# A change to a kernel

A Trainium2 kernel in raw Bass. Each change is traced through the code before it is run; then its result is given, and at the end why.

## The inputs

From the reference program:

~~~python
kernel_name = 'mk_seq_preln_d1_jaxref_r8_1b1e2f'
_drawn_inputs = setup_inputs
def setup_inputs(seed: int=0):
    np.random.seed(seed)
    _w = jnp.asarray
    def _L0_attn_setup():
        import jax, jax.numpy as jnp
        import numpy as np
        B, T, D = (2, 256, 128)
        H = 16
        HD = D // H
        key = jax.random.key(seed)
        ks = jax.random.split(key, 6)
        s = D ** (-0.5)
        x = jax.random.normal(ks[0], (B, T, D), dtype=jnp.float32)
        Wq = jax.random.normal(ks[1], (D, D), dtype=jnp.float32) * s
        Wk = jax.random.normal(ks[2], (D, D), dtype=jnp.float32) * s
        Wv = jax.random.normal(ks[3], (D, D), dtype=jnp.float32) * s
        Wo = jax.random.normal(ks[4], (D, D), dtype=jnp.float32) * s
        bo = jnp.zeros((D,), dtype=jnp.float32)
        return {'x': x, 'Wq': Wq, 'Wk': Wk, 'Wv': Wv, 'Wo': Wo, 'bo': bo}
    _L0_attn_in = _L0_attn_setup()
    def _L0_ffn_setup():
        import jax, jax.numpy as jnp
        import numpy as np
        TEMPERATURE = 1.0
        TOPK = 2
        key = jax.random.key(seed)
        ks = jax.random.split(key, 6)
        S, B, H, F, E = (256, 4, 128, 512, 8)
        x = jax.random.normal(ks[0], (S, B, H), dtype=jnp.float32)
        gate_w = jax.random.normal(ks[1], (E, H), dtype=jnp.float32) * (1.0 / np.sqrt(H))
        w1 = jax.random.normal(ks[2], (E, H, F), dtype=jnp.float32) * (1.0 / np.sqrt(H))
        b1 = jnp.zeros((E, F), dtype=jnp.float32)
        w2 = jax.random.normal(ks[3], (E, F, H), dtype=jnp.float32) * (1.0 / np.sqrt(F))
        b2 = jnp.zeros((E, H), dtype=jnp.float32)
        return {'x': x, 'gate_w': gate_w, 'w1': w1, 'b1': b1, 'w2': w2, 'b2': b2}
    _L0_ffn_in = _L0_ffn_setup()
    _d = {'L0_attn_x': _L0_attn_in['x'], 'L0_attn_Wq': _L0_attn_in['Wq'], 'L0_attn_Wk': _L0_attn_in['Wk'], 'L0_attn_Wv': _L0_attn_in['Wv'], 'L0_attn_Wo': _L0_attn_in['Wo'], 'L0_attn_bo': _L0_attn_in['bo'], 'L0_ffn_gate_w': _L0_ffn_in['gate_w'], 'L0_ffn_w1': _L0_ffn_in['w1'], 'L0_ffn_b1': _L0_ffn_in['b1'], 'L0_ffn_w2': _L0_ffn_in['w2'], 'L0_ffn_b2': _L0_ffn_in['b2']}
    _x0 = _d['L0_attn_x']
    _d['L0_attn_x'] = jax.random.normal(jax.random.fold_in(jax.random.key(seed), 1), (8, 512, 128), dtype=_x0.dtype)
    del _x0
    return _d
def setup_inputs(seed=0):
    import zlib
    import numpy as np
    out = dict(_drawn_inputs(seed))
    spreads = {'L0_attn_bo': (0.0, 0.1), 'L0_ffn_b1': (0.0, 0.274), 'L0_ffn_b2': (0.0, 0.1)}
    factors = {}
    for name, (base, spread) in spreads.items():
        noise = np.random.default_rng([zlib.crc32(name.encode()), seed]).standard_normal(out[name].shape)
        drawn = base * np.exp(spread * noise) if base else spread * noise
        out[name] = jnp.asarray(drawn.astype(out[name].dtype))
    for name, factor in factors.items():
        out[name] = (out[name] * factor).astype(out[name].dtype)
    return out
~~~

## The kernel

This version passes the check below. Parts that the changes do not touch are left out, as marked.

~~~python
from contextlib import ExitStack
import concourse.bass as bass
from concourse import mybir
F32 = mybir.dt.float32
BF16 = mybir.dt.bfloat16
U32 = mybir.dt.uint32
I32 = mybir.dt.int32
ALU = mybir.AluOpType
ACT = mybir.ActivationFunctionType
AX_X = mybir.AxisListType.X
P = 128
BATCH, T, D = 8, 512, 128
HEADS = 16
HD = D // HEADS
CH = T // P
TILES = BATCH * CH
GROUPS = 4
GH = HEADS // GROUPS
STEPS = BATCH * GROUPS
# ... lines 20 to 29 left out
E, F, TOPK = 8, 512, 2
FC = F // P
HALVES = 2
HTILES = TILES // HALVES
# ... lines 34 to 39 stand in the diff
DIGITS = ROUND + 3
SLOTS_UP = ROUNDS * ROUND + DIGITS
STATIC0 = BATCH // 2 + 1
STATS = (STATIC0, 0)
RSTD = (STATIC0, 1)
TURN = {(STATIC0, 2): (0, 1), (STATIC0, 3): (2, 3)}
GATE = (STATIC0 + 1, 1)
PICK = ((STATIC0 + 1, 2), (STATIC0 + 1, 3))
COUNT = (STATIC0 + 1, 3)
ROUTE = ((STATIC0 + 2, 0), (STATIC0 + 2, 1))
WEIGHTS = (STATIC0 + 2, 2)
EARLY = (BATCH - 1) * CH
SCORE_TASKS = (
    [[(3, h, 0)] for h in range(GH)]
    + [[(2, h, 0), (0, h, 3 * P)] for h in range(GH)]
    + [[(1, h, 0), (1, h + 1, 2 * P)] for h in range(0, GH, 2)]
# ... lines 56 to 60 left out
PT_COLS = GH * 10 * P
def at_least(eng, sem, n):
    if not isinstance(n, int) or n > 0:
        eng.wait_ge(sem, n)
def there(i):
    return not isinstance(i, int) or i < SLOTS
def at(b, g, step):
    return isinstance(b, int) and divmod(b * GROUPS + g, GROUPS) == step
# ... lines 69 to 81 left out
def layer(nc, x, wq, wk, wv, wo, bo, gate_w, w1, b1, w2, b2, out):
    with ExitStack() as ctx:
        def sb(name, shape, dt=F32):
            return ctx.enter_context(nc.sbuf_tensor(name, shape, dt))
        def ps(name, shape):
            return ctx.enter_context(nc.psum_tensor(name, shape, F32))
        def sem(name):
            return ctx.enter_context(nc.semaphore(name))
        def sems(name, n):
            return [sem(f"{name}{i}") for i in range(n)]
        x_all = sb("x_all", [P, TILES, D])
        stats = sb("stats", [P, TILES, 6])
        mean = sb("mean", [P, TILES])
        rstd = sb("rstd", [P, TILES])
# ... lines 96 to 103 left out
        identf = sb("identf", [P, P])
# ... lines 105 to 107 left out
        xn = sb("xn", [P, 2, CH, D])
        xnT = sb("xnT", [P, 2, T])
        qrest = sb("qrest", [P, 2, T])
# ... lines 111 to 117 stand in the diff
        Qs = sb("Qs", [P, GROUPS, GH, T], BF16)
        Ks = sb("Ks", [P, GROUPS, GH, T], BF16)
        Vs = sb("Vs", [P, GROUPS, CH, GH, VW])
        PT = sb("PT", [P, PT_COLS])
# ... lines 122 to 125 left out
        Os = sb("Os", [P, 2, T])
# ... lines 127 to 129 left out
        w2_sb = sb("w2_sb", [P, E, FC, D])
        b2_b = sb("b2_b", [P, E * D])
        gate_rows = sb("gate_rows", [E, D])
# ... lines 133 to 139 stand in the diff
        cst = sb("cst", [P, E + HTILES + SLOTS_UP])
        back = cst[:, 0:E]
        starts = cst[:, E:E + HTILES]
# ... lines 143 to 146 left out
        rmax, rz = sb("rmax", [P, HTILES]), sb("rz", [P, HTILES])
        picks = sb("picks", [P, E, HTILES], BF16)
        tot, inc, pos, rank = (sb(n, [P, E, HTILES]) for n in ("tot", "inc", "pos", "rank"))
        need = sb("need", [P, E, HTILES])
# ... lines 151 to 171 stand in the diff
        psT = ps("psT", [P, 4, 512])
# ... lines 173 to 175 left out
        x_in, w_in, wo_in, gate_in = sems("x_in", BATCH), sem("w_in"), sem("wo_in"), sem("gate_in")
        wperm, consts, const_step = sem("wperm"), sem("consts"), sem("const_step")
        slots_set, rows_cleared = sem("slots_set"), sem("rows_cleared")
        ln = sem("ln")
        var_done, std_done = sem("var_done"), sem("std_done")
        xn_ready, xT_ready, xT_copied = sems("xn_ready", 2), sems("xT_ready", 2), sems("xT_copied", 2)
        qkv_ready, first_parts, rests, second_parts, v_copied = (
            sems(n, 2) for n in ("qkv_ready", "first_parts", "rests", "second_parts", "v_copied"))
        qsplit_done, ksplit_done = sems("qsplit_done", 2), sems("ksplit_done", 2)
        q_stored, k_stored = sems("q_stored", 2), sems("k_stored", 2)
        xb_done = sem("xb_done")
        qk_loaded, shift_loaded = sems("qk_loaded", GROUPS), sems("shift_loaded", GROUPS)
        v_loaded = sem("v_loaded")
        scores_ready, scores_used = sems("scores_ready", 2), sems("scores_used", 2)
        shift_step, shift_split = sem("shift_step"), sems("shift_split", 2)
        shiftT_ready, shiftT_copied = sem("shiftT_ready"), sem("shiftT_copied")
        prob_ready, prob_done, masked = sems("prob_ready", 2), sems("prob_done", 2), sem("masked")
        pv_done = sems("pv_done", CH)
        heads_copied, headsT_ready, rsum_done, normed = (sem(n) for n in ("heads_copied", "headsT_ready", "rsum_done", "normed"))
        attnT_ready, attnT_copied, o_ready, x2_done = (sem(n) for n in ("attnT_ready", "attnT_copied", "o_ready", "x2_done"))
        gate_padded = sem("gate_padded")
        out_done, pool_turn = sem("out_done"), sem("pool_turn")
        moe_in, smallT, smallT_copied = sem("moe_in"), sem("smallT"), sem("smallT_copied")
        zeros_set, xs_cleared = sem("zeros_set"), sem("xs_cleared")
        iotas, cst_done, sort_consts = sem("iotas"), sem("cst_done"), sem("sort_consts")
        xn2_ready, xn2T_ready, xn2T_copied, scoresT_ready, scoresT_copied, logits_ready, logits_kept = (
            sem(n) for n in ("xn2_ready", "xn2T_ready", "xn2T_copied", "scoresT_ready", "scoresT_copied",
                             "logits_ready", "logits_kept"))
# ... lines 204 to 212 stand in the diff
        CLEAR = 5
        CLEARS = HALVES * BATCH * 16
# ... lines 215 to 217 left out
        def turns_of(eng, body):
            repeat(eng, FULL, body)
            for k in range(FULL, ROUNDS):
                body(k)
        block = ctx.enter_context(nc.Block())
        @block.sync
        def _(sp):
            x_v = x.rearrange("b (c p) d -> b p c d", p=P)
            sp.dma_start(x_all[:, 0:CH, :], x_v[0]).then_inc(x_in[0], 16)
            for dst, src in ((wq_sb, wq), (wk_sb, wk), (wv_sb, wv)):
                sp.dma_start(dst[:, :], src).then_inc(w_in, 16)
            for b in range(1, BATCH):
                sp.dma_start(x_all[:, b * CH:(b + 1) * CH, :], x_v[b]).then_inc(x_in[b], 16)
# ... lines 231 to 243 left out
            def store_parts(pair, u):
                b = pair * 2 + u
                sp.wait_ge(qsplit_done[u], pair + 1)
# ... lines 247 to 249 left out
                sp.wait_ge(ksplit_done[u], pair + 1)
                sp.dma_start(k_dram[b].rearrange("i g r t -> (g r) i t"), kparts[:, u, :, :]).then_inc(k_stored[u], 16)
            store_parts(0, 0)
            store_parts(0, 1)
            sp.wait_ge(q_stored[0], Q_STORES)
            sp.wait_ge(k_stored[0], K_STORES)
            sp.wait_ge(slots_set, GROUPS)
            sp.wait_ge(rows_cleared, 2)
# ... lines 258 to 261 left out
            for u in range(2):
# ... lines 263 to 271 stand in the diff
                sp.wait_ge(shiftT_copied, s + 1)
                sp.dma_start(Qs[SHIFT0:SHIFT0 + SHIFTS, g, :, :],
                             shiftT[:, g % 2, :].unsqueeze(1).to_broadcast([SHIFTS, GH, T])).then_inc(shift_loaded[g], 16)
            def step(b, g, last):
# ... lines 276 to 278 left out
                if g == 0:
                    sp.dma_start(w1_sb[:, bass.ds(b, 1), :].rearrange("p a f -> p (a f)"), w1[b]).then_inc(moe_in, 16)
# ... lines 281 to 285 left out
                if not last:
                    sp.wait_ge(prob_ready[1], (s + 1) * (NPROB // 2))
                    load_qk(b + 1, g)
            load_shift(0, 0)
            with sp.Fori(0, BATCH - 1) as b:
                for g in range(GROUPS):
# ... lines 292 to 324 stand in the diff
            def own_wait():
                pool.sem_inc(pool_turn, 1)
            pool.memset(identf[:, :], 0.0).then_inc(const_step, 1)
# ... lines 328 to 331 left out
            for m in (identf, identb):
                pool.affine_select(out=m[:, :], in_=m[:, :], compare_op=ALU.not_equal, fill=1.0, base=0,
                                   pattern=[[-1, P]], channel_multiplier=1).then_inc(consts, 1)
            pool.affine_select(out=mask_qk[:, :], in_=mask_qk[:, :], compare_op=ALU.is_ge, fill=NEG, base=0,
                               pattern=[[-1, P]], channel_multiplier=1).then_inc(consts, 1)
            for i in range(PARTS):
                pool.affine_select(out=own[:, :], in_=own[:, :], compare_op=ALU.not_equal, fill=1.0,
                                   base=-(SHIFT0 + i * GH), pattern=[[-1, GH]], channel_multiplier=1)\
# ... lines 340 to 344 left out
            pool.memset(Vs[:, :, :, :, :], 0.0).then_inc(const_step, 1)
# ... lines 346 to 352 stand in the diff
            pool.memset(resets[:, :, 0:1], 0.0).then_inc(sort_consts, 1)
            pool.memset(onesb[:, :], 1.0).then_inc(sort_consts, 1)
            pool.memset(ones_e[:, :], 1.0).then_inc(sort_consts, 1)
# ... lines 356 to 361 stand in the diff
            def third_k(pair, u):
# ... lines 363 to 366 left out
            def body(pair):
                for u in range(2):
                    if is_batch(*near(pair, u, -1)):
                        third_k(*near(pair, u, -1))
                    pool.wait_ge(xn_ready[u], pair + 1)
                    xs = x_all[:, bass.ts(pair * 2 + u, CH), :]
                    pool.tensor_tensor(xs, xs, bo_b[:, :].unsqueeze(1).to_broadcast([P, CH, D]), ALU.add)\
                        .then_inc(xb_done, 1)
            over_pairs(pool, body)
            third_k(BATCH // 2 - 1, 1)
            def load_v(b, g):
                own_wait()
# ... lines 379 to 382 left out
            def mask(s, i):
                for slot in sorted({n % 2 for n, task in enumerate(PROB_TASKS) if task[0] == i}):
                    done = max(n // 2 for n, task in enumerate(PROB_TASKS) if task[0] == i and n % 2 == slot) + 1
                    pool.wait_ge(prob_done[slot], s * (NPROB // 2) + done)
                own_wait()
                cols = T - i * P
                square = PT[:, PT0[i]:PT0[i] + GH * cols].rearrange("p (h n) -> p h n", h=GH)[:, :, 0:P]
                pool.affine_select(out=square, in_=square, compare_op=ALU.is_ge, fill=0.0, base=0,
                                   pattern=[[0, GH], [1, P]], channel_multiplier=-1).then_inc(masked, 1)
            def split_shift(s, g):
# ... lines 393 to 395 left out
                own_wait()
# ... lines 397 to 401 left out
                own_wait()
                pool.tensor_copy(nparts[:, par, :, 1, :], nrest[:, par, :, :]).then_inc(shift_step, 1)
                pool.wait_ge(shift_step, s * 3 + 3)
                pool.tensor_tensor(nparts[:, par, :, 2, :], nrest[:, par, :, :], nparts[:, par, :, 1, :], ALU.subtract)\
                    .then_inc(shift_split[par], 1)
            def step(b, g, first, last):
                s = b * GROUPS + g
                mask(s, 0)
                if not (first and g == 0) and not (last and g > 0):
                    pool.wait_ge(pv_done[CH - 1], s)
                    load_v(b + (g + 3) // GROUPS, (g + 3) % GROUPS)
                for i in range(1, CH):
                    mask(s, i)
                if not (last and g >= 2):
                    split_shift(s + 2, (g + 2) % GROUPS)
            pool.wait_ge(const_step, 9)
# ... lines 418 to 426 left out
            with pool.Fori(1, BATCH - 1) as b:
                for g in range(GROUPS):
# ... lines 429 to 455 stand in the diff
            for g in range(GROUPS // 2):
                act.activation(Ks[96:128, g, :, :], own[96:128, :].unsqueeze(2).to_broadcast([32, GH, T]), ACT.Copy)\
                    .then_inc(slots_set, 1)
            def root(t0, t1, n):
                act.wait_ge(var_done, n)
                act.activation(rstd[:, t0:t1], lnt[:, 3, t0:t1], ACT.Sqrt).then_inc(std_done, 1)
            def copy_xn(pair, u):
                act.wait_ge(xT_ready[u], pair + 1)
                at_least(act, qkv_ready[u], pair)
                act.activation(xnT[:, u, :], psS[:, u, :], ACT.Copy).then_inc(xT_copied[u], 1)
# ... lines 466 to 471 left out
            def body(pair):
                for u in range(2):
                    if isinstance(pair, int) and (pair, u) == (0, 1):
                        root(2 * CH, TILES, 2)
                    if is_batch(*near(pair, u, 1)):
                        copy_xn(*near(pair, u, 1))
                    if is_batch(*near(pair, u, -1)):
                        round_rests(*near(pair, u, -1))
                    act.wait_ge(qkv_ready[u], pair + 1)
                    at_least(act, q_stored[u], pair * Q_STORES)
                    at_least(act, k_stored[u], pair * K_STORES)
                    act.activation(qparts[:, u, 0, :], psT[:, 2 * u, :], ACT.Copy, scale=SCALE)
                    act.activation(kparts[:, u, 0, :], psT[:, 2 * u + 1, :], ACT.Copy).then_inc(first_parts[u], 1)
                    act.activation(v_all[:, bass.ts(pair * 2 + u, CH), :].rearrange("p c d -> p (c d)"), ps_v[u][:, :], ACT.Copy)\
                        .then_inc(v_copied[u], 1)
# ... lines 487 to 492 left out
            def exps(s, n):
                i, h0, nh = PROB_TASKS[n]
                slot, cols = n % 2, T - i * P
# ... lines 496 to 530 left out
            def step(b, g, first, last):
# ... lines 532 to 536 left out
                if not (last and g == GROUPS - 1):
                    before = None if first and g == 0 else b - (1 if g == 0 else 0)
# ... lines 539 to 574 left out
            def moe(half):
                def copy_xs(k, u):
                    k = half * (EVEN, ODD)[u] + k
                    act.wait_ge(xs_turned[u], k + 1)
                    at_least(act, h_ready[u], k)
                    act.activation(xsT[:, u, :], psS[:, u, 0:P], ACT.Copy).then_inc(xsT_copied[u], 1)
                def relu(k, u, e):
                    k = half * (EVEN, ODD)[u] + k
                    act.wait_ge(h_ready[u], k + 1)
                    at_least(act, y_ready[u], k)
                    for c in range(FC // 2):
                        last = act.activation(hT[:, u, c * P:(c + 1) * P], psT[:, 2 * u, c * P:(c + 1) * P], ACT.Relu,
                                              bias=b1T[:, bass.ds(e * FC + c, 1)])
                    last.then_inc(relu_act[u], 1)
                for i in range(3):
                    copy_xs(i // 2, i % 2)
                relu(0, 0, experts(act, half, 0)[0])
                def body(k):
                    es = experts(act, half, k)
                    for n in range(ROUND):
                        i = k * ROUND + n
                        if there(i + 1):
                            relu(k * 2 + (n + 1) // 2, (n + 1) % 2, es[n + 1])
                        if there(i + 3):
                            copy_xs(k * 2 + (n + 3) // 2, (n + 3) % 2)
                turns_of(act, body)
# ... lines 601 to 603 left out
        def _(pe):
# ... lines 605 to 614 left out
            def body(pair):
                for u in range(2):
                    if is_batch(*near(pair, u, 1)):
                        turn_xn(*near(pair, u, 1))
                    pe.wait_ge(xT_copied[u], pair + 1)
                    at_least(pe, rests[u], pair)
                    at_least(pe, v_copied[u], pair)
                    pe.matmul(psT[:, 2 * u, :], wqp[:, :], xnT[:, u, :], start=True, stop=True)
                    pe.matmul(psT[:, 2 * u + 1, :], wkp[:, :], xnT[:, u, :], start=True, stop=True)
                    for c in range(CH):
                        last = pe.matmul(ps_v[u][:, c * P:(c + 1) * P], xnT[:, u, c * P:(c + 1) * P], wv_sb[:, :],
                                         start=True, stop=True)
                    last.then_inc(qkv_ready[u], 1)
# ... lines 628 to 637 left out
            def scores(s, b, g, a):
                slot = a % 2
# ... lines 640 to 648 left out
            def probs(s, b, g, n):
                i, h0, nh = PROB_TASKS[n]
                slot, cols = n % 2, T - i * P
# ... lines 652 to 654 left out
                for k in range(nh):
                    h = h0 + k
                    bank, c0 = (k, 0) if i < 2 else (k * cols // 512, k * cols % 512)
# ... lines 658 to 679 left out
            def turn_heads(s, g, copied):
# ... lines 681 to 685 left out
                last.then_inc(headsT_ready, 1)
# ... lines 687 to 696 left out
                last.then_inc(o_ready, 1)
# ... lines 698 to 704 stand in the diff
                for i, rows in enumerate(rowsT):
                    last = pe.matmul(bank[i * 32:(i + 1) * 32, :], gateT[:, :], rows, start=True, stop=True)
# ... lines 707 to 712 left out
            def count_rows(half):
# ... lines 714 to 716 left out
                pe.matmul(psM[:, E * HTILES:2 * E * HTILES], onesb[:, :], pk, start=True, stop=True).then_inc(ranks_ready, 1)
            def step(b, g, first, last):
# ... lines 719 to 721 left out
                before = not (first and g == 0)
# ... lines 723 to 802 left out
            pe.wait_ge(logits_kept, 2)
# ... lines 804 to 814 stand in the diff
                    pe.wait_ge(w1_copied[u], k + 1)
                    at_least(pe, relu_act[u], k)
                    at_least(pe, relu_dve[u], k)
                    for c in range(FC):
                        bank, c0 = 2 * u + c // (FC // 2), c % (FC // 2) * P
                        last = pe.matmul(psT[:, bank, c0:c0 + P], w1_t[:, u, c * P:(c + 1) * P], xsT[:, u, :],
                                         start=True, stop=True)
                    last.then_inc(h_ready[u], 1)
                def contract(k, u, e):
                    k = half * (EVEN, ODD)[u] + k
                    pe.wait_ge(relu_act[u], k + 1)
                    pe.wait_ge(relu_dve[u], k + 1)
                    at_least(pe, y_copied[u], k)
                    for c in range(FC):
                        last = pe.matmul(ps_v[u][:, 0:D], hT[:, u, c * P:(c + 1) * P],
                                         w2_sb[:, bass.ds(e, 1), c, :].rearrange("p a d -> p (a d)"),
# ... lines 831 to 837 stand in the diff
                    for n in range(ROUND):
                        i = k * ROUND + n
                        if there(i + 1):
                            expand(k * 2 + (n + 1) // 2, (n + 1) % 2)
# ... lines 842 to 848 stand in the diff
                moe(half)
        @block.vector
        def _(dve):
            links = [0]
            def link(ins):
                links[0] += 1
                ins.then_inc(ln, 1)
                dve.wait_ge(ln, links[0])
            def row_stats(t0, t1):
# ... lines 858 to 865 left out
                dve.scalar_tensor_tensor(var, both, 1.0 / D, sq, ALU.mult, ALU.add).then_inc(var_done, 1)
# ... lines 867 to 900 left out
            def body(pair):
                for u in range(2):
                    start = isinstance(pair, int) and (pair, u) == (0, 0)
                    if is_batch(*near(pair, u, 2)) and not start:
                        first_norm(*near(pair, u, 2))
                    if is_batch(*near(pair, u, -1)):
                        third_q(*near(pair, u, -1))
                    dve.wait_ge(first_parts[u], pair + 1)
                    at_least(dve, ksplit_done[u], pair)
                    dve.scalar_tensor_tensor(qrest[:, u, :], psT[:, 2 * u, :], SCALE, qparts[:, u, 0, :], ALU.mult, ALU.subtract)
                    dve.tensor_tensor(krest[:, u, :], psT[:, 2 * u + 1, :], kparts[:, u, 0, :], ALU.subtract)\
                        .then_inc(rests[u], 1)
                    if start:
                        invert(2 * CH, TILES, 2)
                        first_norm(1, 0)
# ... lines 916 to 924 stand in the diff
                    slot = a % 2
                    if a == 0:
                        at_least(dve, shift_split[par], b * 2 + g // 2)
                    dve.wait_ge(scores_ready[slot], s * (NSCORE // 2) + a // 2 + 1)
# ... lines 929 to 937 left out
                    last.then_inc(scores_used[slot], 1)
            def norm(s, b, g):
                dve.wait_ge(headsT_ready, s + 1)
# ... lines 941 to 946 left out
                dve.tensor_tensor(dst, o[:, :, :, 0:HD], rsum[:, :, :].unsqueeze(3).to_broadcast([P, CH, GH, HD]),
                                  ALU.mult).then_inc(normed, 1)
            def add_attention(b):
                dve.wait_ge(o_ready, b + 1)
                xs = x_all[:, bass.ts(b, CH), :]
                dve.tensor_tensor(xs, psM[:, :].rearrange("p (c d) -> p c d", c=CH), xs, ALU.add).then_inc(x2_done, 1)
            def batch_stats(b):
                dve.wait_ge(x2_done, b + 1)
                for c in range(CH):
                    t = b * CH + c
                    last = dve.bn_stats(stats[:, bass.ds(t, 1), :].rearrange("p a s -> p (a s)"), x_all[:, t, :])
# ... lines 958 to 964 stand in the diff
                dve.wait_ge(logits_ready, half + 1)
                dve.tensor_copy(lg[:, :, :].rearrange("p (b c) e -> p b c e", c=CH),
                                psM[:, :].rearrange("p (c b e) -> p b c e", c=CH, b=BATCH // HALVES)[:, :, :, 0:E])\
# ... lines 968 to 973 left out
            def pick_best(half):
                keep_logits(half)
                link(dve.tensor_reduce(rmax[:, :], lg[:, :, :], AX_X, ALU.max))
                dve.tensor_tensor(lg[:, :, :], lg[:, :, :], wide(rmax[:, :]), ALU.subtract).then_inc(lg_done, 1)
# ... lines 978 to 983 stand in the diff
                link(dve.tensor_tensor(rt[:, :, :], rest[:, :, :], wide(rmax[:, :]), ALU.is_equal))
# ... lines 985 to 1016 left out
            def place_rows(half):
                for k, oh in enumerate((oh1, oh2)):
                    link(dve.tensor_tensor(rt[:, :, :], oh[:, :, :], pos[:, :, :].rearrange("p e t -> p t e"), ALU.mult))
                    link(dve.tensor_reduce(dstf[:, :], rt[:, :, :], AX_X, ALU.add))
                    link(dve.tensor_copy(place[:, half, k, :], dstf[:, :]))
# ... lines 1022 to 1027 stand in the diff
                for d in reversed(digit[:-2]):
                    link(dve.scalar_tensor_tensor(packed[:, :], packed[:, :], float(E), d, ALU.mult, ALU.add))
                dve.tensor_copy(turns[:, half, :], packed[:, :]).then_inc(routed, 1)
            def step(b, g, first, last):
                s = b * GROUPS + g
                ahead = (s + 2, b + (g + 2) // GROUPS, (g + 2) % GROUPS)
                more = not (last and g >= 2)
                if g == 1 and not first:
                    add_attention(b - 1)
                if at(b, g, PICK[0]):
                    pick_best(0)
                if at(b, g, ROUTE[0]):
                    keep_ranks(0)
                if more:
                    maxima(*ahead, range(5))
                if not (first and g == 0):
                    norm(s - 1, b - (1 if g == 0 else 0), (g + 3) % GROUPS)
                if at(b, g, PICK[1]):
                    pick_second(0)
                if at(b, g, STATS):
                    dve.wait_ge(stats_done, BATCH // HALVES)
                    row_stats(0, HTILES)
                if more:
# ... lines 1051 to 1092 left out
            def moe(half):
                def copy_w1(k, u, e):
                    k = half * (EVEN, ODD)[u] + k
                    at_least(dve, h_ready[u], k)
                    dve.tensor_copy(w1_t[:, u, :], w1_sb[:, bass.ds(e, 1), :].rearrange("p a f -> p (a f)"))\
                        .then_inc(w1_copied[u], 1)
                def relu(k, u, e):
                    k = half * (EVEN, ODD)[u] + k
                    dve.wait_ge(h_ready[u], k + 1)
# ... lines 1102 to 1106 left out
                    last.then_inc(relu_dve[u], 1)
                def copy_y(k, u, e):
                    k = half * (EVEN, ODD)[u] + k
                    dve.wait_ge(y_ready[u], k + 1)
# ... lines 1111 to 1119 stand in the diff
                    es = experts(dve, half, k)
                    for n in range(ROUND):
                        i = k * ROUND + n
                        if there(i + 1):
                            relu(k * 2 + (n + 1) // 2, (n + 1) % 2, es[n + 1])
                        if there(i + 3):
# ... lines 1126 to 1146 stand in the diff
def kernel(**inputs):
# ... lines 1148 to 1161 left out
~~~

## The check

Each version is built for the chip and then run in the instruction-level simulator with its race detector on. The run must end, and the outputs must be finite and agree with the reference within bounds. A version can fail by a data race, a semaphore race, a deadlock, NaN or inf, wrong values, a read of memory that it has not written, or a refusal by the build. The simulator fills memory that was never written with NaN and refuses most reads of bytes that still belong to an earlier tile.

## Change 1, to the kernel above

~~~diff
--- before.py
+++ after.py
@@ -34,6 +34,9 @@
 HPAIRS = BATCH // HALVES // 2
 SLOTS = (HTILES * P * TOPK + E * (P - 1)) // P
 EVEN, ODD = (SLOTS + 1) // 2, SLOTS // 2
+TOKEN, BEST = D, D + 1
+XW = D + 2
+YROWS = (HTILES + 1) * P * 2
 ROUND = 4
 ROUNDS = -(-SLOTS // ROUND)
 FULL = (SLOTS - 5) // ROUND
@@ -111,7 +114,7 @@
         krest = sb("krest", [P, 2, T])
         rows3T = sb("rows3T", [P, T])
         scoresT = sb("scoresT", [P, T])
-        zeros = sb("zeros", [P, D])
+        pad_row = sb("pad_row", [P, XW])
         qparts = sb("qparts", [P, 2, PARTS, T], BF16)
         kparts = sb("kparts", [P, 2, PARTS, T], BF16)
         v_all = sb("v_all", [P, TILES, D])
@@ -133,7 +136,7 @@
         gateT = sb("gateT", [P, P // CH])
         b1_rows = sb("b1_rows", [E * FC, P])
         b1T = sb("b1T", [P, E * FC])
-        xn2 = sb("xn2", [P, TILES, D])
+        xn2 = sb("xn2", [P, TILES, XW])
         tri = sb("tri", [P, P], BF16)
         onesb = sb("onesb", [P, P], BF16)
         ints = sb("ints", [P, E + HTILES + SLOTS_UP], I32)
@@ -151,21 +154,25 @@
         nt, ends, base = (sb(n, [P, E]) for n in ("nt", "ends", "base"))
         past = sb("past", [P, SLOTS_UP, E])
         eidf = sb("eidf", [P, SLOTS_UP])
+        slot_expert = sb("slot_expert", [P, HALVES, SLOTS_UP])
         packed = sb("packed", [P, ROUNDS])
+        token2i = sb("token2i", [P, TILES + 1], I32)
+        xs_t = sb("xs_t", [P, ROUND, XW])
+        y_row = sb("y_row", [P, ROUND], I32)
         turns = sb("turns", [P, HALVES, ROUNDS], I32)
         dstf = sb("dstf", [P, HTILES])
         place = sb("place", [P, HALVES, TOPK, HTILES], I32)
         wgt = sb("wgt", [P, HALVES, TOPK, HTILES])
-        xs_t = Os[:, 0, 0:2 * D].rearrange("p (u d) -> p u d", u=2)
         xsT = Os[:, 0, 2 * D:4 * D].rearrange("p (u d) -> p u d", u=2)
         y_t = Os[:, 1, 0:2 * D].rearrange("p (u d) -> p u d", u=2)
         rowsT = [xn[:, 0, :, :].rearrange("p c d -> p (c d)"), xn[:, 1, :, :].rearrange("p c d -> p (c d)"),
                  xnT[:, 1, :], rows3T[:, :]]
         w1_t = qrest
         hT = krest
-        yg = [v_all[:, :, :], PT[:, 0:TILES * D].rearrange("p (t d) -> p t d", d=D)]
-        xs_dram = [nc.dram_tensor(f"sorted_x{i}", [SLOTS * P, D], F32, kind="Internal").ap() for i in range(HALVES)]
-        ys_dram = [nc.dram_tensor(f"sorted_y{i}", [SLOTS * P, D], F32, kind="Internal").ap() for i in range(HALVES)]
+        yg = [v.rearrange("p (t k d) -> p t k d", t=HTILES, k=TOPK)
+              for v in (v_all[:, :, :].rearrange("p t d -> p (t d)"), PT[:, 0:TILES * D])]
+        xs_dram = [nc.dram_tensor(f"sorted_x{i}", [SLOTS * P, XW], F32, kind="Internal").ap() for i in range(HALVES)]
+        ys_dram = [nc.dram_tensor(f"rows_y{i}", [YROWS, D], F32, kind="Internal").ap() for i in range(HALVES)]
         q_dram = nc.dram_tensor("q_parts", [BATCH, GROUPS, PARTS, HD * GH, T], BF16, kind="Internal").ap()
         k_dram = nc.dram_tensor("k_parts", [BATCH, PARTS, GROUPS, HD * GH, T], BF16, kind="Internal").ap()
         psS = ps("psS", [P, 2, 512])
@@ -204,9 +211,12 @@
         stats_done = sem("stats_done")
         lg_done, exp_done, picks_done, ranks_ready, ranks_kept, routed = (
             sem(n) for n in ("lg_done", "exp_done", "picks_done", "ranks_ready", "ranks_kept", "routed"))
-        scattered, gathered, combined = sems("scattered", HALVES), sems("gathered", HALVES), sems("combined", HALVES)
-        xs_loaded, xs_turned, xsT_copied, w1_copied, h_ready, relu_act, relu_dve, y_ready, y_copied, y_stored = (
-            sems(n, 2) for n in ("xs_loaded", "xs_turned", "xsT_copied", "w1_copied", "h_ready",
+        scattered, combined = sems("scattered", HALVES), sem("combined")
+        results_loaded, best_added = sems("results_loaded", BATCH), sem("best_added")
+        tokens_set, row_found = sem("tokens_set"), sem("row_found")
+        xs_loaded = sems("xs_loaded", ROUND)
+        xs_turned, xsT_copied, w1_copied, h_ready, relu_act, relu_dve, y_ready, y_copied, y_stored = (
+            sems(n, 2) for n in ("xs_turned", "xsT_copied", "w1_copied", "h_ready",
                                  "relu_act", "relu_dve", "y_ready", "y_copied", "y_stored"))
         QK_LOADS = (1 + PARTS) * 16
         Q_STORES, K_STORES = GROUPS * 16, 16
@@ -263,9 +273,10 @@
                 sp.wait_ge(q_stored[u], Q_STORES * BATCH // 2)
                 sp.wait_ge(k_stored[u], K_STORES * BATCH // 2)
             def clear(half, slot, n):
-                sp.dma_start(xs_dram[half].rearrange("(p n) d -> p n d", p=P)[:, bass.ds(slot, n), :],
-                             zeros[:, :].unsqueeze(1).to_broadcast([P, n, D])).then_inc(xs_cleared, 16)
+                sp.dma_start(xs_dram[half].rearrange("(n p) d -> p n d", p=P)[:, bass.ds(slot, n), :],
+                             pad_row[:, :].unsqueeze(1).to_broadcast([P, n, XW])).then_inc(xs_cleared, 16)
             sp.wait_ge(zeros_set, 1)
+            sp.wait_ge(tokens_set, 1)
             for half in range(HALVES):
                 clear(half, (BATCH - 1) * CLEAR, SLOTS - (BATCH - 1) * CLEAR)
             def load_shift(s, g):
@@ -292,33 +303,37 @@
                     step(b, g, False)
             for g in range(GROUPS):
                 step(BATCH - 1, g, True)
+            def load_results(half):
+                for u in range(2):
+                    sp.wait_ge(y_stored[u], (half + 1) * (EVEN, ODD)[u] * 16)
+                for b in range(BATCH // HALVES):
+                    rows = ys_dram[half][b * CH * P * 2:(b + 1) * CH * P * 2, :].rearrange("(t p k) d -> p t (k d)", p=P, k=TOPK)
+                    sp.dma_start(yg[half][:, b * CH:(b + 1) * CH, :, :].rearrange("p t k d -> p t (k d)"), rows)\
+                        .then_inc(results_loaded[half * (BATCH // HALVES) + b], 16)
             def moe(half):
-                def load(i, k, u):
-                    at_least(sp, xs_turned[u], half * (EVEN, ODD)[u] + k)
-                    sp.dma_start(xs_t[:, u, :], xs_dram[half][bass.ts(i, P), :]).then_inc(xs_loaded[u], 16)
-                def store(i, k, u):
-                    sp.wait_ge(y_copied[u], half * (EVEN, ODD)[u] + k + 1)
-                    sp.dma_start(ys_dram[half][bass.ts(i, P), :], y_t[:, u, :]).then_inc(y_stored[u], 16)
+                before = [-(-(SLOTS - n) // ROUND) * half for n in range(ROUND)]
+                def load(i, k, n):
+                    u = n % 2
+                    tiles = half * (EVEN, ODD)[u] + k * 2 + n // 2 - 1
+                    if isinstance(k, int) and k == 0:
+                        tiles = half * (EVEN, ODD)[u]
+                    at_least(sp, xs_turned[u], tiles)
+                    at_least(sp, row_found, half * SLOTS + (k * ROUND + n - ROUND + 1 if not (isinstance(k, int) and k == 0) else 0))
+                    sp.dma_start(xs_t[:, n, :], xs_dram[half][bass.ts(i, P), :]).then_inc(xs_loaded[n], 16)
                 sp.wait_ge(scattered[half], TOPK * HTILES * 16)
-                sp.wait_ge(headsT_ready, STEPS)
-                for i in range(5):
-                    load(i, i // 2, i % 2)
                 def body(k):
                     for n in range(ROUND):
-                        i = k * ROUND + n
-                        if there(i):
-                            store(i, k * 2 + n // 2, n % 2)
-                        if there(i + 5):
-                            load(i + 5, k * 2 + (n + 5) // 2, (n + 5) % 2)
+                        if there(k * ROUND + n):
+                            load(k * ROUND + n, k, n)
                 turns_of(sp, body)
-            for half in range(HALVES):
-                moe(half)
+            moe(0)
+            load_results(0)
+            moe(1)
+            load_results(1)
             o_v = out.rearrange("b (c p) d -> b p c d", p=P)
-            for half in range(HALVES):
-                for b in range(BATCH // HALVES):
-                    sp.wait_ge(combined[half], (b + 1) * CH)
-                    bb = half * (BATCH // HALVES) + b
-                    sp.dma_start(o_v[bb], x_all[:, bb * CH:(bb + 1) * CH, :]).then_inc(out_done, 16)
+            for b in range(BATCH):
+                sp.wait_ge(combined, (b + 1) * CH)
+                sp.dma_start(o_v[b], x_all[:, b * CH:(b + 1) * CH, :]).then_inc(out_done, 16)
             sp.wait_ge(out_done, 16 * BATCH)
         @block.gpsimd
         def _(pool):
@@ -346,7 +361,7 @@
             pool.wait_ge(const_step, 8)
             pool.memset(Vs[:, :, :, :, HD:HD + 1], 1.0).then_inc(const_step, 1)
             pool.memset(gateT[:, :], 0.0).then_inc(gate_padded, 1)
-            pool.memset(zeros[:, :], 0.0).then_inc(zeros_set, 1)
+            pool.memset(pad_row[:, 0:D], 0.0).then_inc(zeros_set, 1)
             pool.memset(tri[:, :], 0.0).then_inc(const_step, 1)
             pool.memset(resets[:, :, :], 1.0).then_inc(sort_consts, 1)
             pool.wait_ge(sort_consts, 1)
@@ -356,6 +371,8 @@
             pool.wait_ge(const_step, 10)
             pool.affine_select(out=tri[:, :], in_=tri[:, :], compare_op=ALU.is_ge, fill=1.0, base=0,
                                pattern=[[-1, P]], channel_multiplier=1).then_inc(sort_consts, 1)
+            pool.iota(token2i[:, 0:TILES], pattern=[[0, HALVES], [2 * P, HTILES]], base=0, channel_multiplier=2).then_inc(iotas, 1)
+            pool.iota(token2i[:, TILES:], pattern=[[0, 1]], base=2 * P * HTILES, channel_multiplier=2).then_inc(iotas, 1)
             pool.iota(ints[:, 0:E], pattern=[[1, E]], base=-E, channel_multiplier=0).then_inc(iotas, 1)
             pool.iota(ints[:, E:E + HTILES], pattern=[[P, HTILES]], base=0, channel_multiplier=0).then_inc(iotas, 1)
             pool.iota(ints[:, E + HTILES:], pattern=[[1, SLOTS_UP]], base=0, channel_multiplier=0).then_inc(iotas, 1)
@@ -429,27 +446,36 @@
                     step(b, g, False, False)
             for g in range(GROUPS):
                 step(BATCH - 1, g, False, True)
-            def scatter(half):
-                pool.wait_ge(routed, half + 1)
-                pool.wait_ge(xs_cleared, CLEARS)
-                for t in range(HTILES):
-                    for k in range(TOPK):
-                        pool.indirect_dma_start(
-                            out=xs_dram[half], out_offset=bass.IndirectOffsetOnAxis(ap=place[:, half, k, t:t + 1], axis=0),
-                            in_=xn2[:, half * HTILES + t, :], in_offset=None).then_inc(scattered[half], 16)
-            def gather(half):
-                for u in range(2):
-                    pool.wait_ge(y_stored[u], (half + 1) * (EVEN, ODD)[u] * 16)
-                for t in range(HTILES):
-                    for k in range(TOPK):
-                        pool.indirect_dma_start(
-                            out=yg[half][:, k * HTILES + t, :], out_offset=None, in_=ys_dram[half],
-                            in_offset=bass.IndirectOffsetOnAxis(ap=place[:, half, k, t:t + 1], axis=0))\
-                            .then_inc(gathered[half], 16)
-            for half in range(HALVES):
-                scatter(half)
-            for half in range(HALVES):
-                gather(half)
+            def scatter(half, t, k):
+                pool.indirect_dma_start(
+                    out=xs_dram[half], out_offset=bass.IndirectOffsetOnAxis(ap=place[:, half, k, t:t + 1], axis=0),
+                    in_=xn2[:, half * HTILES + t, :], in_offset=None).then_inc(scattered[half], 16)
+            def store_y(half, k, n):
+                u = n % 2
+                pool.wait_ge(y_copied[u], half * (EVEN, ODD)[u] + k * 2 + n // 2 + 1)
+                own_wait()
+                pool.indirect_dma_start(
+                    out=ys_dram[half], out_offset=bass.IndirectOffsetOnAxis(ap=y_row[:, n:n + 1], axis=0),
+                    in_=y_t[:, u, :], in_offset=None).then_inc(y_stored[u], 16)
+            pool.wait_ge(routed, 1)
+            pool.wait_ge(xs_cleared, CLEARS)
+            for t in range(HTILES):
+                for k in range(TOPK):
+                    scatter(0, t, k)
+            for k in range(ROUNDS):
+                for n in range(ROUND):
+                    if there(k * ROUND + n):
+                        store_y(0, k, n)
+                    t = (k - 1) * ROUND // TOPK + n // TOPK
+                    if k >= 1 and t < HTILES:
+                        if (t, n) == (0, 0):
+                            pool.wait_ge(routed, 2)
+                        scatter(1, t, n % TOPK)
+            def body(k):
+                for n in range(ROUND):
+                    if there(k * ROUND + n):
+                        store_y(1, k, n)
+            turns_of(pool, body)
         @block.scalar
         def _(act):
             act.wait_ge(const_step, 7)
@@ -698,7 +724,7 @@
             def turn_rows(b, bank):
                 pe.wait_ge(xn2_ready, b + 1)
                 for c in range(CH):
-                    last = pe.transpose(bank[:, c * P:(c + 1) * P], xn2[:, b * CH + c, :], identf[:, :])
+                    last = pe.transpose(bank[:, c * P:(c + 1) * P], xn2[:, b * CH + c, 0:D], identf[:, :])
                 last.then_inc(xn2T_ready, 1)
             def score_experts(half, bank):
                 pe.wait_ge(xn2T_copied, (half + 1) * (BATCH // HALVES))
@@ -804,11 +830,11 @@
             count_rows(1)
             pe.wait_ge(ranks_kept, HALVES)
             def moe(half):
-                def turn_xs(k, u):
-                    k = half * (EVEN, ODD)[u] + k
-                    pe.wait_ge(xs_loaded[u], (k + 1) * 16)
-                    at_least(pe, xsT_copied[u], k)
-                    pe.transpose(psS[:, u, 0:P], xs_t[:, u, :], identf[:, :]).then_inc(xs_turned[u], 1)
+                def turn_xs(k, n):
+                    u = n % 2
+                    pe.wait_ge(xs_loaded[n], (-(-(SLOTS - n) // ROUND) * half + k + 1) * 16)
+                    at_least(pe, xsT_copied[u], half * (EVEN, ODD)[u] + k * 2 + n // 2)
+                    pe.transpose(psS[:, u, 0:P], xs_t[:, n, 0:D], identf[:, :]).then_inc(xs_turned[u], 1)
                 def expand(k, u):
                     k = half * (EVEN, ODD)[u] + k
                     pe.wait_ge(xsT_copied[u], k + 1)
@@ -831,7 +857,7 @@
                                          start=(c == 0), stop=(c == FC - 1))
                     last.then_inc(y_ready[u], 1)
                 for i in range(3):
-                    turn_xs(i // 2, i % 2)
+                    turn_xs(0, i)
                 expand(0, 0)
                 def body(k):
                     es = experts(pe, half, k)
@@ -842,7 +868,7 @@
                         if there(i):
                             contract(k * 2 + n // 2, n % 2, es[n])
                         if there(i + 3):
-                            turn_xs(k * 2 + (n + 3) // 2, (n + 3) % 2)
+                            turn_xs(k + (n + 3) // ROUND, (n + 3) % ROUND)
                 turns_of(pe, body)
             pe.wait_ge(moe_in, (1 + 2 * E) * 16)
             for half in range(HALVES):
@@ -916,9 +942,12 @@
             over_pairs(dve, body)
             third_q(BATCH // 2 - 1, 1)
             dve.wait_ge(xb_done, BATCH)
-            dve.wait_ge(iotas, 3)
+            dve.wait_ge(iotas, 5)
             dve.wait_ge(sort_consts, 5)
             link(dve.tensor_copy(cst[:, :], ints[:, :]))
+            dve.tensor_copy(xn2[:, :, TOKEN], token2i[:, 0:TILES])
+            dve.memset(pad_row[:, BEST:], 1.0)
+            dve.tensor_copy(pad_row[:, TOKEN:BEST], token2i[:, TILES:]).then_inc(tokens_set, 1)
             def maxima(s, b, g, tasks):
                 par = g % 2
                 for a in tasks:
@@ -958,7 +987,7 @@
                 last.then_inc(stats_done, 1)
             def normalise(b):
                 for t in range(b * CH, (b + 1) * CH):
-                    last = dve.tensor_scalar(xn2[:, t, :], x_all[:, t, :], mean[:, t:t + 1], rstd[:, t:t + 1],
+                    last = dve.tensor_scalar(xn2[:, t, 0:D], x_all[:, t, :], mean[:, t:t + 1], rstd[:, t:t + 1],
                                              ALU.subtract, ALU.mult)
                 last.then_inc(xn2_ready, 1)
             def keep_logits(half):
@@ -978,6 +1007,7 @@
                 dve.wait_ge(lg_done, half + 1)
                 link(dve.tensor_scalar(rt[:, :, :], lg[:, :, :], 0.0, None, ALU.is_equal))
                 pick_first(oh1)
+                dve.tensor_copy(xn2[:, half * HTILES:(half + 1) * HTILES, BEST], rz[:, :])
             def pick_second(half):
                 link(dve.scalar_tensor_tensor(rest[:, :, :], oh1[:, :, :], NEG, lg[:, :, :], ALU.mult, ALU.add))
                 link(dve.tensor_reduce(rmax[:, :], rest[:, :, :], AX_X, ALU.max))
@@ -1022,6 +1052,7 @@
                 link(dve.tensor_tensor(past[:, :, :], wide(slot_no), across(ends[:, :], SLOTS_UP), ALU.is_ge))
                 link(dve.tensor_reduce(eidf[:, :], past[:, :, :], AX_X, ALU.add))
                 link(dve.tensor_scalar(eidf[:, :], eidf[:, :], float(E - 1), None, ALU.min))
+                dve.tensor_scalar(slot_expert[:, half, :], eidf[:, :], float(-E), None, ALU.add)
                 digit = [eidf[:, n:n + ROUND * ROUNDS].rearrange("p (k n) -> p k n", n=ROUND)[:, :, 0]
                          for n in range(DIGITS)]
                 link(dve.scalar_tensor_tensor(packed[:, :], digit[-1], float(E), digit[-2], ALU.mult, ALU.add))
@@ -1111,9 +1142,19 @@
                     at_least(dve, y_stored[u], k * 16)
                     dve.tensor_tensor(y_t[:, u, :], ps_v[u][:, 0:D], b2_b[:, bass.ts(e, D)], ALU.add)\
                         .then_inc(y_copied[u], 1)
+                def find_rows(k, n):
+                    dve.wait_ge(xs_loaded[n], (-(-(SLOTS - n) // ROUND) * half + k + 1) * 16)
+                    dve.scalar_tensor_tensor(y_row[:, n:n + 1], xs_t[:, n, BEST:XW],
+                                             slot_expert[:, half, bass.ds(k * ROUND + n, 1)], xs_t[:, n, TOKEN:BEST],
+                                             ALU.not_equal, ALU.add).then_inc(row_found, 1)
                 es = experts(dve, half, 0)
                 copy_w1(0, 0, es[0])
                 copy_w1(0, 1, es[1])
+                if half:
+                    for u in range(2):
+                        dve.wait_ge(y_stored[u], (EVEN, ODD)[u] * 16)
+                find_rows(0, 0)
+                find_rows(0, 1)
                 relu(0, 0, es[0])
                 copy_w1(1, 0, es[2])
                 def body(k):
@@ -1126,21 +1167,31 @@
                             copy_w1(k * 2 + (n + 3) // 2, (n + 3) % 2, es[n + 3])
                         if there(i):
                             copy_y(k * 2 + n // 2, n % 2, es[n])
+                        if there(i + 2):
+                            find_rows(k + (n + 2) // ROUND, (n + 2) % ROUND)
                         if half == 0 and isinstance(k, int) and i < 3:
                             (rank_rows, place_rows, weights)[i](1)
+                        if half == 1 and n in (1, 3) and not (isinstance(k, int) and k >= HTILES // 2):
+                            combine(0, k * 2 + n // 2, None)
                 turns_of(dve, body)
-            def combine(half):
-                dve.wait_ge(gathered[half], TOPK * HTILES * 16)
-                for t in range(HTILES):
-                    xt = x_all[:, half * HTILES + t, :]
-                    link(dve.scalar_tensor_tensor(xt, yg[half][:, t, :], wgt[:, half, 0, t:t + 1], xt, ALU.mult, ALU.add))
-                    dve.scalar_tensor_tensor(xt, yg[half][:, HTILES + t, :], wgt[:, half, 1, t:t + 1], xt,
-                                             ALU.mult, ALU.add).then_inc(combined[half], 1)
+            def combine(half, t, batch):
+                if batch is None:
+                    if isinstance(t, int) and t == 0:
+                        for b in range(BATCH // HALVES):
+                            dve.wait_ge(results_loaded[b], 16)
+                else:
+                    dve.wait_ge(results_loaded[batch], 16)
+                tile = half * HTILES + t
+                xt = x_all[:, bass.ds(tile, 1), :].rearrange("p a d -> p (a d)")
+                results = [yg[half][:, bass.ds(t, 1), k, :].rearrange("p a d -> p (a d)") for k in range(TOPK)]
+                dve.scalar_tensor_tensor(xt, results[0], wgt[:, half, 0, bass.ds(t, 1)], xt, ALU.mult, ALU.add).then_inc(best_added, 1)
+                dve.wait_ge(best_added, tile + 1)
+                dve.scalar_tensor_tensor(xt, results[1], wgt[:, half, 1, bass.ds(t, 1)], xt, ALU.mult, ALU.add).then_inc(combined, 1)
             dve.wait_ge(moe_in, (1 + 2 * E) * 16)
             for half in range(HALVES):
                 moe(half)
-            for half in range(HALVES):
-                combine(half)
+            for t in range(HTILES):
+                combine(1, t, (HTILES + t) // CH)
 _INS = ["L0_attn_x", "L0_attn_Wq", "L0_attn_Wk", "L0_attn_Wv", "L0_attn_Wo", "L0_attn_bo",
         "L0_ffn_gate_w", "L0_ffn_w1", "L0_ffn_b1", "L0_ffn_w2", "L0_ffn_b2"]
 _OUTS = [((BATCH, T, D), "float32")]
~~~

### Trace

1. Hunks in order.
- New constants TOKEN=128, BEST=129, XW=130, YROWS=17·256=4352.
- `zeros` becomes `pad_row` [P,130]; `xn2` widens to 130.
- New tiles `slot_expert`, `token2i`, `xs_t` [P,4,130] (no longer in `Os`), `y_row`; `yg` becomes [p,t,k,d]; `xs_dram` rows 130 wide; `ys_dram` [4352,128].
- Semaphores: one `combined`; new `results_loaded`, `best_added`, `tokens_set`, `row_found`; four `xs_loaded`; `gathered` removed.
- SP `clear`: new layout, waits `tokens_set`.
- SP `moe`: loads only, `headsT_ready` wait removed, new `load_results`.
- Pool: memset `pad_row[:, 0:D]`, two iotas, `store_y` as an indirect scatter, half 1's scatters interleaved, gather removed.
- PE: `0:D` slices, `turn_xs(k, n)`.
- DVE: `iotas` 5, token column, pad columns, BEST column, `slot_expert`, `find_rows`, new `combine`.

2. Constants. HTILES=16, SLOTS=(4096+1016)//128=39, EVEN=20, ODD=19, ROUNDS=10, FULL=8. Rounds 0..7 go through `repeat`, rounds 8 and 9 are Python integers. The body of `repeat` is left out. Loads per slot n and half: 10, 10, 10, 9, matching `-(-(SLOTS - n) // ROUND)`.

3. `xs_t` reuse. Load i overwrites slot n, last used by tile i−4. For k=1, n=0 the wait is `xs_turned[0]` ≥ 1 (turn 0) and `row_found` ≥ 1 (find 0). For k=1, n=3 it is `xs_turned[1]` ≥ 2 (turns 1, 3) and `row_found` ≥ 4. For k=9, n=2 it is `xs_turned[0]` ≥ 18 (turn 34) and `row_found` ≥ 35. Half 1, k=0 waits for 20 or 19 turns and 39 finds. Both readers are covered, provided k=0 reaches `load` as an integer. A symbolic k=0 would give `tiles` = −1 and `row_found` ≥ −3, and the deciding lines are left out. The removed `headsT_ready` wait guarded `xs_t` inside `Os`, which it has left.

4. Deadlock in half 0? Load 4 needs turn 0 and find 0, both in prologues. Find i+2 needs load i+2, which needs find i−2, already issued. Pool's `pool.wait_ge(routed, 2)` stands at k=1, n=0, after `store_y` of tile 4. DVE's `copy_y` of tile 6 needs store 4, which is already issued. The routing of half 1 is triggered by `half == 0 and isinstance(k, int) and i < 3`, a line of the passing code that implies round 0 is run as an integer. `routed` then reaches 2 in round 0, before Pool needs it. Half 1's scatters run for k=1..8 with t=0..15, 32 in all, meeting `TOPK * HTILES * 16`. No cycle.

5. `combine(0, …)` inside half 1. t=0 at round 0, n=1 waits for `results_loaded[0..3]`. SP issues those after `y_stored` ≥ 320 and 304, which needs only half 0's work. Rounds 0..7 give t=0..15; rounds 8 and 9 are skipped by `k >= HTILES // 2`. `best_added` and `combined` run 1..16, then 17..32, matching `tile + 1` and `(b + 1) * CH`. Counts agree.

6. Index arithmetic. `token2i` = 2·(128t+p); the pad rows carry 4096+2p, and with +1 at most 4351 < 4352. The line `scalar_tensor_tensor(y_row, BEST, slot_expert, TOKEN, not_equal, add)` gives token·2 + (best≠expert). The load view `(t p k) d -> p t (k d)` reads row (128t+p)·2+k, which agrees. Within one slot a pad row in partition p maps to 4096+2p+1, since 1.0 never equals eidf−8 ≤ −1, so indices are unique per DMA. Whether `rz` holds e−8 after `pick_first` is left out; `back` = −8..−1 fits that reading.

7. Pad rows across DMAs. Stores on different u share no semaphore. Any two slots with a pad row in the same partition both write row 4096+2p+1. The last tile of expert e is followed directly by tiles of e+1, but the trailing empty slots are adjacent. 4096 rows plus padding take about 36 slots, so slots 36..38 are all padding. Store 37 (u=1) waits `y_copied[1]`, whose `copy_y` waits only `y_stored[1]`. Nothing waits for store 36's completion on `y_stored[0]` before store 37 is issued. The Trainium skill, "DMA: Bandwidth & Descriptors", states that two DMAs through the same engine are not ordered and that only the completion semaphore orders them. This is an unordered write-after-write in DRAM. Statically, every adjacent pair of stores also names the whole of `ys_dram[half]`.

8. `y_row` write to Pool's read. Find i+2 is issued in step i, and `copy_y` of tile i+2 comes two steps later on DVE. Pool waits for that `y_copied`. A later instruction's increment on the same in-order queue covers it.

9. `y_row` overwrite. Find j (slot j%4) overwrites the indices of store j−4. It follows `copy_y` of tile j−2, which waits `y_stored[u]` ≥ k·16, where k is that tile's index on u. That count includes store j−4, which has the same parity. For j=6: `copy_y` of tile 4 has k=2 and waits for 32, covering stores 0 and 2. Closed. At the half boundary the explicit `y_stored` waits close it.

10. DVE same-engine neighbours. `dve.tensor_copy(xn2[..., BEST], rz[:, :])` reads `rz`, and carries no increment and no `link`. Whether `pick_first` links its write of `rz` is left out. `pick_second` calls `pick_first` again, or `weights` rewrites `rz` by its name; both are left out. The BEST column is read by Pool's scatter after `routed`, a later DVE increment. `dve.tensor_scalar(slot_expert…)` follows a linked `eidf`. It is read by `find_rows` much later, after linked instructions whose waits pass only on later completions. `eidf` is rewritten for half 1 after further links. The Trainium skill, "VectorE: DVE Perf Modes", warns about a read directly after a write without a semaphore; no printed pair here is directly adjacent without one.

11. `pad_row`. Pool writes columns 0..127 (`zeros_set`). DVE writes 129 and then 128, with `tokens_set` on the last, and SP waits for both. DVE reaches that line after `xb_done` and `iotas` 5, neither of which depends on SP's later work. The in-loop clears come after it on SP.

12. `yg` loads. `v_all` and `PT` are overwritten after half 0's stores, long after attention. Half 1's load into `PT` follows all of `moe(1)`. Every token row 0..4095 is written once when step 6 holds. `load_results` waits for all stores, and same-u stores are serialized through `copy_y`, so the counts are unambiguous.

13. Scatters of half 1 read `place[:, 1]` after `routed` 2 and target distinct rows. Operands: the int32 output of `find_rows` comes from exact small floats. The strided column copies are legal for DVE in SBUF. SBUF growth is about 3 KiB; the total cannot be formed from the printed lines.

14. Weighing. The slot counts and waits close, and no deadlock was found. The open fault is step 7: consecutive indirect stores on alternate semaphores write the same pad rows 4097..4351 of `ys_dram` with nothing between them. This holds whenever two adjacent slots carry padding in a common partition, which the trailing empty slots make near certain. The values written there are never read, so the outputs would be right; the forecast is a data race reported in DRAM.

Verdict before the run: it fails with a data race (chance of passing: 36 in 100).

### Result

The version failed with a data race.

~~~text
RaceCondition: Single-core race (core 0)
WRITE(rows_y0) without proper synchronization with prior op WRITE(rows_y0) that updates y_stored0 to 304, but this WRITE only waited on y_stored0 >= 288. Both are SDMA packets (numbered per (queue, engine) ring, over the whole run, in the order their producers registered them): prior is packet #100 on SWDGE queue 0 (qPoolDynamic) engine 5; current is packet #101 on SWDGE queue 0 (qPoolDynamic) engine 5: same ring (engine 5), but no packet from #100 up to (not including) #101 carries DMB or WB, and a bit on the later packet itself orders nothing before it. Remedy: DMB or WB on the earlier packe [cut]
Prior Instruction I-1551 :  PL DMACopy out=[dt.float32@rows_y0_set:[[128, 4352], [1, 128]]] in=[dt.float32@Os_set+512:[[1024, 128], [1, 128]], dt.int32@y_row_set:[[4, 128], [1, 1]], R[Pool_last_index_1549]] queue=qPoolDynamic mode=Copy oob_is_err=True cce_op=AluOpType.bypass single_packet=False ant_dge_precooked=False  update:S[y_stored0]+=16
Current Instruction I-1556 :  PL DMACopy out=[dt.float32@rows_y0_set:[[128, 4352], [1, 128]]] in=[dt.float32@Os_set+640:[[1024, 128], [1, 128]], dt.int32@y_row_set+1:[[4, 128], [1, 1]], R[Pool_last_index_1554]] queue=qPoolDynamic mode=Copy oob_is_err=True cce_op=AluOpType.bypass single_packet=False ant_dge_precooked=False  update:S[y_stored1]+=16
~~~

## Trying a fix

Step 7 found it: the prior write, raising `y_stored0` to 304 = 19·16, is store 36; the current one, on `y_stored1`, is store 37, covered only to 288. The remedy text is cut. `store_y` must wait for its predecessor's completion, in both halves.

~~~diff
--- before.py
+++ after.py
@@ -454,4 +454,5 @@
                 u = n % 2
                 pool.wait_ge(y_copied[u], half * (EVEN, ODD)[u] + k * 2 + n // 2 + 1)
+                at_least(pool, y_stored[1 - u], (half * (EVEN, ODD)[1 - u] + k * 2 + n // 2 + u) * 16)
                 own_wait()
                 pool.indirect_dma_start(
~~~

Store 37 now waits for `y_stored[0]` at 304, and each store waits for exactly the opposite-parity stores already issued, so all writes to one `ys_dram` form a chain. Counts at the half boundary are 19 and then 21, both reachable, so no cycle arises. The remaining risk is what the race hid: half 1's loop with `combine`, the loads into `yg`, and the values resting on the left-out `pick_first`. Chance of passing: 76 in 100.

The patched version passed the check.

The run confirms the chain: with each store waiting for its predecessor, half 1, `combine` and the loads into `yg` also passed; the patched version was not run on a chip. The patch cures the fault with more order than needed: pairs sharing no pad row wait too, so two stores no longer overlap, and Pool's interleaved scatters of half 1 queue behind those waits. Both halves use `store_y`; no other place needs it.

## Why change 1 failed

One ring does not order two writes. The message offers barrier bits; the Trainium skill, "DMA: Bandwidth & Descriptors", leaves those to the descriptor generators and gives authors the completion semaphore. Before the change each slot had rows of its own, `bass.ts(i, P)`, so stores in flight together could not collide. `load_results` reads rows 0..4095 alone, so on a chip the unordered pad writes would not reach the outputs.

The trace in hindsight. Step 7 decided it, naming stores 36 and 37, the reported pair.

Its "slots 36..38 are all padding" was a guess. A first report at 36 and 37, not at 35 and 36, makes it likely that slot 36 still holds tokens. Its remark that stores name the whole of `ys_dram[half]` is true but not the cause: earlier neighbours on alternate semaphores went unreported.

Steps 2 to 6 and 10 rested on left-out lines (`repeat`, `pick_first`, `weights`). The patched version leaves those lines as they were and passed, so none of the doubts showed as a second fault in this check; the lines themselves stay unseen.

To carry over. When a contiguous store becomes an indirect scatter and padding rows get dummy destinations, check whether two DMAs that can be in flight together share a dummy row; indices unique within one DMA do not order writes across DMAs. If two share a row, the later has to be ordered behind the earlier, for example by a wait for the earlier's full completion count, or the sharing has to be removed, for example with dummy rows of its own for each.
